# A change to a kernel

A Trainium2 kernel in raw Bass. Each change is traced through the code before it is run; then its result is given, and at the end why.

## The inputs

The reference program's inputs, by name, type and shape:

~~~text
x: float32 [64, 256, 256]
ctx_768: float32 [64, 120, 192]
L0_xattn_Wq: float32 [256, 256]
L0_xattn_Wk: float32 [192, 256]
L0_xattn_Wv: float32 [192, 256]
L0_xattn_Wo: float32 [256, 256]
L0_xattn_bo: float32 [256]
L0_ffn_ln1_g: float32 [256]
L0_ffn_ln1_b: float32 [256]
L0_ffn_w1: float32 [1024, 256]
L0_ffn_b1: float32 [1024]
L0_ffn_ln2_g: float32 [1024]
L0_ffn_ln2_b: float32 [1024]
L0_ffn_w2: float32 [256, 1024]
L0_ffn_b2: float32 [256]
~~~

## The kernel

This version passes the check below. Parts that the changes do not touch are left out, as marked.

~~~python
from contextlib import ExitStack
import numpy as np
import concourse.bass as bass
from concourse import mybir
P = 128
ALU = mybir.AluOpType
ACT = mybir.ActivationFunctionType
AX = mybir.AxisListType
F32 = mybir.dt.float32
F16 = mybir.dt.float16
BF16 = mybir.dt.bfloat16
HEADS = 8
LN_EPS = 1e-5
QMAX = 127.0
CLIP = 1e-5
MAGIC = 12582912.0
HALF_ONE = 1536.0
SUM_SCALE = 1.0 / 64.0
MAGIC_H = MAGIC + float(0x6600)
def live(b, n):
    return not isinstance(b, int) or 0 <= b < n
def after(eng, sem, count):
    if not (isinstance(count, int) and count <= 0):
        eng.wait_ge(sem, count)
def steps(eng, first, last, skew_first, skew_last, body, unroll=2, aside={}):
    skew_last -= (skew_last - skew_first) % unroll
    for i in range(first, skew_first):
        body(i, i % unroll)
        if i in aside:
            aside[i]()
    with eng.Fori(skew_first, skew_last - unroll + 1, unroll) as i:
        for n in range(unroll):
            body(i + n, n)
    for i in range(skew_last, last):
        body(i, i % unroll)
        if i in aside:
            aside[i]()
def xattn_ffn(nc, x, x_t, ctx_t_in, wq, wk, wv, wo, bo, ln1_g, ln1_b, w1, b1, ln2_g, ln2_b, w2, b2, out):
    NB, ROWS, D = x.shape
    KV = ctx_t_in.shape[3]
    F = w1.shape[2]
    T = ROWS // P
    C = D // P
# ... lines 44 to 48 left out
    NBIAS = 6
    b1_rows = nc.dram_tensor("b1_rows", [NBIAS, F], BF16, kind="Internal").ap()
    r_rows = nc.dram_tensor("r_rows", [NB, ROWS], F32, kind="Internal").ap()
    with ExitStack() as ctx:
        def sb(name, shape, dt=F32, scope=ctx):
            return scope.enter_context(nc.sbuf_tensor(name, shape, dt))
        def sem(name):
            return ctx.enter_context(nc.semaphore(name))
        banks = ctx.enter_context(nc.psum_tensor("banks", [P, 8, 512], F32))
        bank = [banks[:, n, :] for n in range(4)]
        pair_a = banks[:, 4:6, :]
        pair_b = banks[:, 6:8, :]
        ident_h = sb("ident_h", [P, P], F16)
        ident_b = sb("ident_b", [P, P], BF16)
# ... lines 63 to 70 left out
        head_sel = sb("head_sel", [P, T * C, KV], F16)
        wq_c = sb("wq_c", [P, C, D])
        wo_sb = sb("wo_sb", [P, C, D])
        w_kv = sb("w_kv", [P, 3, D])
        bo_bc = sb("bo_bc", [P, D])
        neg_half = sb("neg_half", [P, 2 * T])
# ... lines 77 to 92 stand in the diff
        s_sel = sem("s_sel")
        w_load = sem("w_load")
        b1_load = sem("b1_load")
        rows_load = sem("rows_load")
# ... lines 97 to 103 stand in the diff
        s_head = sem("s_head")
        wq_sum = sem("wq_sum")
        wq_centred = sem("wq_centred")
        mag_done = sem("mag_done")
# ... lines 108 to 132 left out
        sc_ps = sem("sc_ps")
        probs_done = sem("probs_done")
# ... lines 135 to 152 left out
        h_clipped = sem("h_clipped")
        h_scaled = sem("h_scaled")
# ... lines 155 to 160 stand in the diff
        o_p = bank[1].rearrange("p (c n) -> p c n", c=C)
        nmt_p = bank[1][:, 0:P // 2].bitcast(F16)
        proj = banks[:, 2:4, :]
        k_p = bank[2][:, 0:C * KV].rearrange("p (c n) -> p c n", c=C)
        v_p = bank[3][0:KV, 0:D]
# ... lines 166 to 189 left out
        w2_sum = sb("w2_sum", [P, D], BF16)
        neg_one = sb("neg_one", [P, P], F16)
# ... lines 192 to 222 stand in the diff
        g_maxed = sem("g_maxed")
        g_clipped = sem("g_clipped")
        gqs_done = sem("gqs_done")
        gdq_done = sem("gdq_done")
        gq_done = sem("gq_done")
        gt_ps = sem("gt_ps")
        gt_done = sem("gt_done")
# ... lines 230 to 235 stand in the diff
        x_sq = sb("x_sq", [P, 2, T, D], BF16, scope=early_mem)
        r_bc = sb("r_bc", [P, 2, ROWS], scope=early_mem)
        ctx_t = sb("ctx_t", [P, 2, 2, KV], scope=early_mem)
        w1_raw = sb("w1_raw", [P, C, F], scope=early_mem)
        w2_raw = sb("w2_raw", [P, FC, D], scope=early_mem)
# ... lines 241 to 256 stand in the diff
        k_t = sb("k_t", [P, 2, C, KV], scope=late_mem)
        v_sb = sb("v_sb", [KV, 4, D], scope=late_mem)
        o_raw = sb("o_raw", [P, 2, C, ROWS], scope=late_mem)
        late_mem.close()
        res = sb("res", [P, 4, T, D], scope=ffn_mem)
# ... lines 262 to 278 stand in the diff
            return min(b, NB) if isinstance(b, int) else b
        with nc.Block() as block:
            @block.sync
            def _(sp):
                def load_rows():
                    for dst, src in ((g1_bc, ln1_g), (b1n_bc, ln1_b), (b2_bc, b2)):
                        sp.dma_start(dst[:, :], src.rearrange("(a n) -> a n", a=1).to_broadcast([P, D])).then_inc(rows_load, 16)
                def load_bias():
                    sp.dma_start(b1_row[:, :], b1.rearrange("(a n) -> a n", a=1)).then_inc(b1_load, 16)
                def load_weight(n):
                    part = slice(n % 4 * F * C // 4, (n % 4 + 1) * F * C // 4)
                    raw, src = ((w1_raw, w1), (w2_raw, w2))[n // 4]
                    sp.dma_start(raw[:, :, :].rearrange("p a n -> p (a n)")[:, part],
                                 src.rearrange("p a n -> p (a n)")[:, part]).then_inc(w_load, 16)
                def store_bias():
                    sp.wait_ge(s_b1, 4)
                    for row, parts in ((0, 3), (3, 2), (5, 1)):
                        sp.dma_start(b1_rows[row:row + parts].rearrange("(a r) n -> a (r n)", a=1),
                                     b1_part[0:1, 0:parts, :].rearrange("a r n -> a (r n)")).then_inc(bias_stored, 16)
# ... lines 298 to 305 stand in the diff
                def load_gains():
                    sp.wait_ge(x_ssq, NB * T)
                    for dst, src in ((g2_bc, ln2_g), (b2n_bc, ln2_b)):
                        sp.wait_ge(kvq_ps, NB)
                        sp.dma_start(dst[:, :], src.rearrange("(a n) -> a n", a=1).to_broadcast([P, F])).then_inc(gains_loaded, 16)
                aside = {-3: load_last, 0: load_rows, W_STEP - 1: load_bias, W_STEP + 9: store_bias, W_STEP + 10: place_bias, NB - 1: load_gains}
                aside.update({W_STEP + n: (lambda n=n: load_weight(n)) for n in range(8)})
# ... lines 313 to 320 stand in the diff
                        sp.dma_start(ctx_t[:, q, :, :], ctx_t_in[b]).then_inc(ctx_loaded[q], 16)
                        after(sp, h_centred, b - 5)
                        sp.dma_start(xt[:, q, :, :], x_t[b]).then_inc(xt_loaded[q], 16)
                    b = i + 5
                    if live(b, NB):
                        after(sp, x_ssq, (b - 1) * T)
                        sp.dma_start(x_in[:, q, :, :], x[b].rearrange("(t p) n -> p t n", p=P)).then_inc(x_loaded[q], 16)
# ... lines 328 to 334 left out
                    if live(b, NB):
                        after(sp, x1_stored[r], (b - r) * 4)
                        sp.dma_start(xr[:, r, :, :], x[b].rearrange("(t p) n -> p t n", p=P)).then_inc(xr_loaded[r], 16)
                    b, r = i - 3, (n + 1) % 4
                    if live(b, NB):
                        sp.wait_ge(b2_done, b + 1)
                        sp.dma_start(out[b].rearrange("(t p) n -> p t n", p=P), xr[:, r, :, :]).then_inc(x1_stored[r], 16)
                    b = i + 3
# ... lines 343 to 349 stand in the diff
            @block.gpsimd
            def _(pool):
                for n, m in enumerate((ident_h, ident_b)):
                    pool.memset(m[:, :], 0.0).then_inc(s_id, 1)
# ... lines 354 to 362 stand in the diff
                pool.wait_ge(s_map, 3)
                pool.affine_select(out=head_map[:, :, :], in_=head_map[:, :, :], compare_op=ALU.not_equal, fill=1.0,
# ... lines 365 to 372 left out
                pool.wait_ge(s_const, N_CONST)
                def bias_here():
                    pool.wait_ge(s_load, 16 * 2)
                def round_weight(m):
# ... lines 377 to 386 stand in the diff
                    k = 5 * m
                    pool.wait_ge(scale_inv, m + 1)
                    pool.tensor_copy(bias_row[:, v, :, 0:3], h_inv[:, v, :].unsqueeze(3).to_broadcast([P, n, T, 3])).then_inc(split_chain, 1)
                    pool.wait_ge(split_chain, k + 1)
                    pool.tensor_tensor(h_res[:, v, :], h_inv[:, v, :], bias_row[:, v, :, 0], ALU.subtract).then_inc(split_chain, 1)
                    pool.wait_ge(split_chain, k + 2)
                    pool.tensor_copy(bias_row[:, v, :, 3:5], h_res[:, v, :].unsqueeze(3).to_broadcast([P, n, T, 2])).then_inc(split_chain, 1)
                    pool.wait_ge(split_chain, k + 3)
# ... lines 395 to 406 stand in the diff
                    pool.tensor_tensor(xr[:, r, :, :], xr[:, r, :, :], bo_bc[:, :].unsqueeze(1).to_broadcast([P, T, D]),
                                       ALU.add).then_inc(xr_done, 1)
                def add_b2(b, r):
                    pool.wait_ge(h_centred, b + 1)
                    pool.tensor_tensor(xr[:, r, :, :], xr[:, r, :, :], b2_bc[:, :].unsqueeze(1).to_broadcast([P, T, D]),
                                       ALU.add).then_inc(b2_done, 1)
# ... lines 413 to 420 left out
                def attn(i, n):
# ... lines 422 to 438 left out
                    if live(b, NB):
                        after(pool, h_affine, b - 1)
                        pool.wait_ge(f_ve_done, b + 1)
                        pool.tensor_tensor(f_r[:, p, :], f_ve[:, p, :], neg_half[:, 0:T], ALU.pow).then_inc(f_r_done, 1)
                    b = i - 3
                    if live(b, NB):
                        quantise(b, (n + 1) % 4)
# ... lines 446 to 480 stand in the diff
                    pool.tensor_tensor(f_r[:, m % 2, :], f_ve[:, m % 2, :], neg_half[:, 0:T], ALU.pow).then_inc(f_r_done, 1)
# ... lines 482 to 488 stand in the diff
                quantise(NB - 3, 1)
                add_b2(NB - 2, 2)
                ffn(1, 1)
                power(NB - 1, 3)
                quantise(NB - 2, 2)
# ... lines 494 to 505 stand in the diff
            def _(dve):
                dve.memset(ones[:, :], 1.0).then_inc(s_const, 1)
                dve.memset(neg_one[:, :], -HALF_ONE).then_inc(s_const, 1)
# ... lines 509 to 511 left out
                for c in range(C * T):
                    dve.memset(sum_sel[:, c, SR * c:SR * (c + 1)], SUM_SCALE).then_inc(s_const, 1)
# ... lines 514 to 541 left out
                def split_bias(n):
# ... lines 543 to 546 left out
                    else:
                        dve.wait_ge(s_b1, n)
                        dst = b1_row[:, :] if n == 1 else b1_part[:, 2, :]
                        dve.tensor_tensor(dst, b1_row[:, :], b1_part[:, n // 2, :], ALU.subtract).then_inc(s_b1, 1)
                def invert_scales(n):
                    v = slice(SPLIT[n], SPLIT[n + 1])
                    dve.wait_ge(hq_done, SPLIT[n + 1])
# ... lines 554 to 559 stand in the diff
                aside.update({W_STEP + 14 + n: (lambda n=n: clamp_weight(n)) for n in range(4)})
                aside.update({W_STEP + 4 + n: (lambda n=n: split_bias(n)) for n in range(4)})
                def attn(i, n):
                    p, q = n % 2, 1 - n % 2
                    r1, r2 = (n + 1) % 4, (n + 2) % 4
                    b = i - 2
                    if live(b, NB):
                        dve.wait_ge(xr_done, b + 1)
                        dve.wait_ge(y_ps, b + 1)
                        dve.tensor_tensor(xr[:, r2, :, :], y_p, xr[:, r2, :, :], ALU.add).then_inc(x1_done, 1)
# ... lines 570 to 592 left out
                    if live(b, NB):
# ... lines 594 to 597 left out
                        for t in range(T):
                            last = dve.scalar_tensor_tensor(out=h[:, r1, t, :], in0=h[:, r1, t, :],
# ... lines 600 to 626 left out
                    if live(b, NB):
                        after(dve, hq_cast, b - 3)
                        for t in range(T):
                            last = dve.scalar_tensor_tensor(out=h[:, r2, t, :], in0=xr[:, r2, t, :],
# ... lines 631 to 639 left out
                    if live(b, NB):
                        if not live(i - 2, NB):
                            dve.wait_ge(h_maxed, b + 1)
                            dve.tensor_scalar(h_cl[:, q, :], h_max[:, q, :], CLIP, 1.0 / QMAX,
                                              ALU.max, ALU.mult).then_inc(h_clipped, 1)
                        dve.wait_ge(h_clipped, b + 1)
                        dve.reciprocal(h_qs[:, q, :], h_cl[:, q, :]).then_inc(h_scaled, 1)
                    b = i + 2
                    if live(b, NB):
# ... lines 649 to 651 left out
                        dve.tensor_tensor(q_t[:, p, :, :].rearrange("p m (t n) -> p m t n", t=T),
# ... lines 653 to 681 stand in the diff
                    dve.tensor_tensor(xr[:, r, :, :], y_p, xr[:, r, :, :], ALU.add).then_inc(x1_done, 1)
                def invert(b, r):
# ... lines 684 to 686 left out
                    dve.reciprocal(inv_sum[:, p, :], sum_p).then_inc(inv_done, 1)
# ... lines 688 to 693 left out
                def weigh(b, r):
                    p = r % 2
                    dve.wait_ge(y_ps, b - 1)
                    dve.wait_ge(o_done, b + 1)
                    dve.wait_ge(spread_ps, b + 1)
                    dve.tensor_tensor(o_t[:, p, :, :], spread_p, o_raw[:, p, :, :], ALU.mult).then_inc(on_done, 1)
# ... lines 700 to 712 left out
                def centre_h(b, r):
                    p = r % 2
                    dve.wait_ge(hq_cast, b - 3)
                    for t in range(T):
                        last = dve.scalar_tensor_tensor(out=h[:, r, t, :], in0=xr[:, r, t, :],
# ... lines 718 to 720 left out
                def affine_h(b, r):
# ... lines 722 to 724 left out
                    for t in range(T):
                        last = dve.scalar_tensor_tensor(out=h[:, r, t, :], in0=h[:, r, t, :],
# ... lines 727 to 745 left out
                weigh(NB - 2, 2)
                dve.wait_ge(gains_loaded, 32)
                centre(0, 0)
                add_y(NB - 2, 2)
                ffn(0, 0, True)
                invert(NB - 1, 3)
# ... lines 752 to 769 stand in the diff
                act.dma_start(wq_sb[:, :, :], wq.rearrange("(c p) n -> p c n", p=P)).then_inc(wq_load, 16)
# ... lines 771 to 774 left out
                def place_weight(n):
                    m, part = n // 2, n % 2
                    raw, wt = ((w1_raw, w1_t), (w2_raw, w2_t))[m]
                    cols = slice(part * C * F // 2, (part + 1) * C * F // 2)
                    act.wait_ge(w_clamped, n + 1)
                    act.activation(wt[:, :, :].rearrange("p a n -> p (a n)")[:, cols],
                                   raw[:, :, :].rearrange("p a n -> p (a n)")[:, cols], ACT.Copy, bias=-MAGIC).then_inc(tern_done, 1)
# ... lines 782 to 788 stand in the diff
                    act.activation(o_raw[:, p, :, :], o_p, ACT.Copy).then_inc(o_done, 1)
                def high_half(b, p):
                    after(act, split_done, b - 1)
                    act.wait_ge(inv_done, b + 1)
                    act.activation(inv_hi[:, p, :], inv_sum[:, p, :], ACT.Copy).then_inc(hi_done, 1)
# ... lines 794 to 802 left out
                def attn(i, n):
# ... lines 804 to 808 left out
                    if live(b, NB):
# ... lines 810 to 814 left out
                        for t in range(T):
                            act.wait_ge(x_summed, b * T + t + 1)
                            act.activation(x_sq[:, p, t, :], x_in[:, p, t, :], ACT.Square, scale=-float(D),
                                           bias=x_sum[:, p, t:t + 1], accum_out=x_dev[:, p, t:t + 1]).then_inc(x_ssq, 1)
# ... lines 819 to 829 left out
                    if live(b, NB):
                        act.wait_ge(kvq_ps, b + 1)
                        act.wait_ge(q_done, b + 1)
                        act.activation(k_t[:, p, :, :], k_p, ACT.Copy).then_inc(k_done, 1)
                        after(act, o_ps, b - 3)
                        act.activation(v_sb[:, r, :], v_p, ACT.Copy).then_inc(v_done, 1)
                def deviation(b, t, p):
                    act.wait_ge(gelu_done, b * T + t + 1)
                    act.activation(g_dev[:, t, :], g[:, p, t, :], ACT.Square, scale=-float(F),
                                   bias=g_sum[:, p, t:t + 1], accum_out=g_ssq[:, p, t:t + 1]).then_inc(ssq_done, 1)
                def gelu(b, t, p):
                    act.wait_ge(u_ps, b * T + t + 1)
# ... lines 842 to 857 stand in the diff
                        after(act, y2_ps, b)
                        act.activation(g_t_words[:, t, :], gt_words[:, t, :], ACT.Copy).then_inc(gt_done, 1)
                def residual(b, t, r):
                    act.wait_ge(y2_ps, b + 1)
                    act.wait_ge(gdq_done, b + 1)
                    if t == 0:
                        after(act, stored[r], (b - r) * 4)
                    act.activation(res[:, r, t, :], y2_p[:, t, :], ACT.Copy, scale=g_dq[:, r, t:t + 1]).then_inc(out_done, 1)
                def ffn(j, n):
                    q = 1 - n % 2
# ... lines 868 to 890 stand in the diff
                cast_rows(NB - 5, 3)
# ... lines 892 to 894 left out
                gelu(0, 0, 0)
# ... lines 896 to 902 stand in the diff
                copy_o(NB - 1, 1)
                for t in range(T):
# ... lines 905 to 919 stand in the diff
                cast_rows(NB - 1, 3)
                steps(act, FFN_L0, FFN_END, FFN_L0, FFN_L1, ffn, 4)
            @block.tensor
            def _(pe):
                low, high = slice(0, HALF), slice(HALF, P)
                def strip(j):
                    return slice(32 * j, 32 * j + 32)
                pe.wait_ge(s_const, N_CONST)
# ... lines 928 to 947 left out
                def sum_weights():
# ... lines 949 to 951 left out
                    for f in range(FC):
# ... lines 953 to 990 stand in the diff
                        for t in range(T):
                            pe.wait_ge(gq_done, b * T + t + 1)
# ... lines 993 to 1000 stand in the diff
                        for t in range(T):
                            pe.wait_ge(gt_done, b * T + t + 1)
                            for f in range(FC):
                                pe.matmul(y2_p[:, t, :], g_t[:, t, f, :], w2_t[:, f, :],
                                          start=(t == 0 and f == 0), stop=False, skip_group_check=True)
                        pe.matmul(y2_p, neg_one[:, :], w2_sum[:, :].unsqueeze(1).to_broadcast([P, T, D]),
                                  start=False, stop=True, skip_group_check=True).then_inc(y2_ps, 1)
# ... lines 1008 to 1027 left out
                def sums(b, p):
                    after(pe, x1_done, b)
                    for c in range(C):
                        for t in range(T):
                            for j in range(HC):
                                last = pe.matmul(sum_p[strip(j), :], sum_sel[0:KV, c * T + t, :],
                                                 probs[:, p, j, c, t * P:(t + 1) * P],
                                                 start=(c == 0 and t == 0), stop=(c == C - 1 and t == T - 1),
                                                 skip_group_check=True)
# ... lines 1037 to 1050 left out
                def scores(b, p):
# ... lines 1052 to 1057 left out
                    for c in range(C):
                        for t in range(T):
                            for j in range(HC):
                                last = pe.matmul(sc_p[:, j, c, t * P:(t + 1) * P], head_sel[strip(j), t * C + c, :],
                                                 nm_t[strip(j), p, :], start=False, stop=(c == C - 1 and t == T - 1),
                                                 skip_group_check=True)
# ... lines 1064 to 1090 left out
                def attn(i, n):
# ... lines 1092 to 1109 left out
                steps(pe, A0, NB - 2, L0, L1, attn, 4, aside)
                maxima(NB - 1, 1)
                values(NB - 3, 1)
# ... lines 1113 to 1119 stand in the diff
                sum_weights()
                pe.wait_ge(probs_done, 4 * (NB - 1))
                scores(NB - 1, 1)
                values(NB - 2, 2)
                project(NB - 3, 1)
                pe.wait_ge(bias_load, 16 * HC)
# ... lines 1126 to 1145 stand in the diff
       "w2_t", "L0_ffn_b2"]
def laid_out(inputs):
# ... lines 1148 to 1150 left out
    turned = a["ctx_768"].transpose(0, 2, 1)
    rest = turned[:, P:, :]
    a["ctx_t"] = np.stack([turned[:, :P, :], np.concatenate([rest, rest], axis=1)], axis=2)
    for name, w in (("w1_t", a["L0_ffn_w1"]), ("w2_t", a["L0_ffn_w2"])):
        rows, cols = w.shape[1], w.shape[0]
# ... lines 1156 to 1171 left out
~~~

## The check

Each version is built for the chip and then run in the instruction-level simulator with its race detector on. The run must end, and the outputs must be finite and agree with the reference within bounds. A version can fail by a data race, a semaphore race, a deadlock, NaN or inf, wrong values, a read of memory that it has not written, or a refusal by the build. The simulator fills memory that was never written with NaN and refuses most reads of bytes that still belong to an earlier tile.

## Change 1, to the kernel above

~~~diff
--- before.py
+++ after.py
@@ -77,16 +77,16 @@
         w1_t = sb("w1_t", [P, C, F], BF16)
         w2_t = sb("w2_t", [P, FC, D], BF16)
         w_mean = sb("w_mean", [P, 2])
-        bias_mov = sb("bias_mov", [P, 512], BF16)
+        bias_mov = sb("bias_mov", [P, F], BF16)
         g1_bc = sb("g1_bc", [P, D])
         b1n_bc = sb("b1n_bc", [P, D])
         b2_bc = sb("b2_bc", [P, D])
         eps_t = sb("eps_t", [P, T])
         inv_d3 = sb("inv_d3", [P, T])
-        inv_f3 = sb("inv_f3", [P, 1])
-        hq = sb("hq", [P, NB, T, D], BF16)
+        hq = sb("hq", [P, 4, T, D], BF16)
+        h_t = sb("h_t", [P, NB, T * C, P], BF16)
         h_dq = sb("h_dq", [P, NB, T])
-        bias_row = sb("bias_row", [P, NB, T, NBIAS], BF16)
+        bias_row = sb("bias_row", [P, NB, T, 32], BF16)
         wq_load = sem("wq_load")
         s_load = sem("s_load")
         kv_load = sem("kv_load")
@@ -97,7 +97,6 @@
         bias_stored = sem("bias_stored")
         bias_load = sem("bias_load")
         b2_done = sem("b2_done")
-        strips_done = sem("strips_done")
         s_const = sem("s_const")
         s_id = sem("s_id")
         s_map = sem("s_map")
@@ -155,6 +154,7 @@
         hdq_done = sem("hdq_done")
         hq_done = sem("hq_done")
         hq_cast = sem("hq_cast")
+        turned = [sem(f"turned{r}") for r in range(4)]
         y_p = bank[0].rearrange("p (t n) -> p t n", t=T)
         sum_p = bank[0][:, 0:P]
         spread_p = bank[0].rearrange("p (c n) -> p c n", c=C)
@@ -192,31 +192,30 @@
         g_sum = sb("g_sum", [P, 2, T])
         g_nm = sb("g_nm", [P, 2, T])
         g_ssq = sb("g_ssq", [P, 2, T])
-        g_var = sb("g_var", [P, 2, T])
         g_ve = sb("g_ve", [P, 2, T])
         g_r = sb("g_r", [P, 2, T])
         g_max = sb("g_max", [P, 2, T])
-        g_cl = sb("g_cl", [P, 2, T])
+        g_cl = sb("g_cl", [P, 4, T])
         g_qs = sb("g_qs", [P, 2, T])
         g_dq = sb("g_dq", [P, 4, T])
         h_inv = sb("h_inv", [P, NB, T])
         h_res = sb("h_res", [P, NB, T])
         h_res2 = sb("h_res2", [P, NB, T])
         table = sb("table", [P, 1])
-        bias_strip = sb("bias_strip", [P, 2, T, F // 512, 32], BF16)
         gains_loaded = sem("gains_loaded")
         w2_summed = sem("w2_summed")
         w2s_ps = sem("w2s_ps")
         scale_done = sem("scale_done")
         scale_inv = sem("scale_inv")
         split_chain = sem("split_chain")
-        ht_ps = sem("ht_ps")
-        ht_done = sem("ht_done")
+        last_split = sem("last_split")
+        bt_ps = sem("bt_ps")
+        bt_done = sem("bt_done")
         u_ps = sem("u_ps")
         gelu_done = sem("gelu_done")
         gnm_done = sem("gnm_done")
         ssq_done = sem("ssq_done")
-        gr_chain = sem("gr_chain")
+        gve_done = sem("gve_done")
         gr_done = sem("gr_done")
         g_centred = sem("g_centred")
         g_affine = sem("g_affine")
@@ -230,6 +229,8 @@
         y2_ps = sem("y2_ps")
         out_done = sem("out_done")
         stored = [sem(f"stored{r}") for r in range(4)]
+        w_abs = sb("w_abs", [P, 2, 2])
+        w_inv = sb("w_inv", [P, 2])
         early_mem = ExitStack()
         x_in = sb("x_in", [P, 2, T, D], scope=early_mem)
         xt = sb("xt", [P, 2, C, ROWS], scope=early_mem)
@@ -241,16 +242,13 @@
         b1_row = sb("b1_row", [1, F], scope=early_mem)
         b1_part = sb("b1_part", [1, 3, F], BF16, scope=early_mem)
         wq_sb = sb("wq_sb", [P, C, D], scope=early_mem)
-        w_abs = sb("w_abs", [P, 2, 2], scope=early_mem)
-        w_inv = sb("w_inv", [P, 2], scope=early_mem)
         early_mem.close()
         ffn_mem = ctx.enter_context(ExitStack())
         g2_bc = sb("g2_bc", [P, F], scope=ffn_mem)
         b2n_bc = sb("b2n_bc", [P, F], scope=ffn_mem)
-        h_t = sb("h_t", [P, 2, T, C, P], BF16, scope=ffn_mem)
         bias_st = sb("bias_st", [P, 2, P], BF16, scope=ffn_mem)
         g = sb("g", [P, 2, T, F], scope=ffn_mem)
-        gn = sb("gn", [P, 2, T, F], scope=ffn_mem)
+        gn_low = sb("gn_low", [P, 2, T, F], scope=ffn_mem)
         late_mem = ExitStack()
         probs = sb("probs", [KV, 2, HC, C, ROWS], scope=late_mem)
         q_t = sb("q_t", [P, 2, C, ROWS], scope=late_mem)
@@ -262,17 +260,18 @@
         g_t = sb("g_t", [P, T, FC, P], F16, scope=ffn_mem)
         late_pad = sb("late_pad", [P, 1024], scope=ffn_mem)
         g_dev = sb("g_dev", [P, T, F], BF16, scope=ffn_mem)
-        gn_half = gn[:, :, :, :].bitcast(F16)
+        gn_high = sb("gn_high", [P, 2, T, F], scope=ffn_mem)
+        gn = [gn_low[:, 0, :, :], gn_low[:, 1, :, :], gn_high[:, 0, :, :], gn_high[:, 1, :, :]]
+        gn_half = [a.bitcast(F16) for a in gn]
         gt_p = banks[:, 0:T, :].bitcast(F16).rearrange("p t (f n) -> p t f n", n=P)
         gt_words = banks[:, 0:T, :]
         g_t_words = g_t[:, :, :, :].rearrange("p t f n -> p t (f n)").bitcast(F32)
         y2_p = bank[2].rearrange("p (t n) -> p t n", t=T)
-        ht_p = bank[3][:, 0:C * P].bitcast(BF16).rearrange("p (t c n) -> p t c n", t=T, c=C)
         biast_p = bank[3][:, 512 - P:512]
         u_p = [pair_a.rearrange("p a n -> p (a n)"), pair_b.rearrange("p a n -> p (a n)")]
         A0, L0, L1 = -5, 24, NB - 5
         FFN_L0, FFN_L1, FFN_END = 4, NB - 3, NB + 3
-        N_CONST = 7 + C * T
+        N_CONST = 6 + C * T
         SPLIT = (0, (NB - 12) // 2, NB - 12, NB)
         W_STEP = 4
         def left(b):
@@ -298,8 +297,7 @@
                 def place_bias():
                     sp.wait_ge(bias_stored, 16 * 3)
                     for k in range(HC):
-                        m = k % 2
-                        sp.dma_start(bias_mov[32 * k:32 * k + NBIAS, :], b1_rows[:, m * 512:(m + 1) * 512]).then_inc(bias_load, 16)
+                        sp.dma_start(bias_mov[32 * k:32 * k + NBIAS, :], b1_rows[:, :]).then_inc(bias_load, 16)
                 def load_last():
                     sp.dma_start(wo_sb[:, :, :], wo.rearrange("(c p) n -> p c n", p=P)).then_inc(s_load, 16)
                     sp.dma_start(bo_bc[:, :], bo.rearrange("(a n) -> a n", a=1).to_broadcast([P, D])).then_inc(s_load, 16)
@@ -313,8 +311,14 @@
                 def store_r(b, q):
                     sp.wait_ge(r_done, b + 1)
                     sp.dma_start(r_rows[b].rearrange("(p t) -> p t", t=T), x_r[:, q, :]).then_inc(r_stored[q], 16)
+                def turn_rows(b, r):
+                    sp.wait_ge(hq_cast, b + 1)
+                    sp.dma_start(h_t[:, b, :, :], hq[:, r, :, :].rearrange("p t n -> p (t n)"), transpose=True).then_inc(turned[r], 16)
                 def attn(i, n):
                     p, q = n % 2, 1 - n % 2
+                    b = i - 5
+                    if live(b, NB):
+                        turn_rows(b, (n + 3) % 4)
                     b = i + 3
                     if live(b, NB):
                         after(sp, q_done, b - 1)
@@ -343,7 +347,7 @@
                     if live(b, NB):
                         sp.wait_ge(r_stored[q], (b - q) * 8 + 16)
                         sp.dma_start(r_bc[:, q, :], r_rows[b].rearrange("(a n) -> a n", a=1).to_broadcast([P, ROWS])).then_inc(r_loaded[q], 16)
-                steps(sp, A0, NB + 3, L0, L1, attn, 4, aside)
+                steps(sp, A0, NB + 5, L0, L1, attn, 4, aside)
                 for r in range(4):
                     sp.wait_ge(x1_stored[r], NB * 4)
                 sp.wait_ge(bias_load, 16 * HC)
@@ -354,9 +358,9 @@
                     pool.wait_ge(s_id, 2 * n + 1)
                     pool.affine_select(out=m[:, :], in_=m[:, :], compare_op=ALU.not_equal, fill=1.0,
                                        base=0, pattern=[[-1, P]], channel_multiplier=1).then_inc(s_id, 1)
-                for m, value in ((neg_half, -0.5), (eps_t, LN_EPS), (inv_d3, 1.0 / D ** 3), (inv_f3, 1.0 / F ** 3)):
+                for m, value in ((neg_half, -0.5), (eps_t, LN_EPS), (inv_d3, 1.0 / D ** 3)):
                     pool.memset(m[:, :], value).then_inc(s_const, 1)
-                pool.memset(bias_strip[:, :, :, :, :], 0.0).then_inc(s_const, 1)
+                pool.memset(bias_row[:, :, :, :], 0.0).then_inc(s_const, 1)
                 pool.memset(head_map[:, :, :], 0.0).then_inc(s_map, 1)
                 pool.memset(part_sel[:, :], 0.0).then_inc(s_map, 1)
                 pool.memset(spread[:, :, :, :], 0.0).then_inc(s_map, 1)
@@ -377,10 +381,6 @@
                     raw = (w1_raw, w2_raw)[m]
                     pool.wait_ge(mean_done, 2)
                     pool.tensor_scalar(raw[:, :, :], raw[:, :, :], w_inv[:, m:m + 1], MAGIC, ALU.mult, ALU.add).then_inc(w_rounded, 1)
-                def fill_strips(b, p):
-                    after(pool, ht_ps, b - 1)
-                    pool.tensor_copy(bias_strip[:, p, :, :, 0:NBIAS],
-                                     bias_row[:, b, :, :].unsqueeze(2).to_broadcast([P, T, F // 512, NBIAS])).then_inc(strips_done, 1)
                 def split_scales(m):
                     v = slice(SPLIT[m], SPLIT[m + 1])
                     n = SPLIT[m + 1] - SPLIT[m]
@@ -395,12 +395,7 @@
                     pool.tensor_tensor(h_res2[:, v, :], h_res[:, v, :], bias_row[:, v, :, 3], ALU.subtract).then_inc(split_chain, 1)
                     pool.wait_ge(split_chain, k + 4)
                     pool.tensor_copy(bias_row[:, v, :, 5], h_res2[:, v, :]).then_inc(split_chain, 1)
-                def first_strips():
-                    split_scales(1)
-                    pool.wait_ge(split_chain, 10)
-                    fill_strips(0, 0)
-                    fill_strips(1, 1)
-                aside = {-1: bias_here, 1: lambda: pool.wait_ge(rows_load, 16 * 3), NB - 6: lambda: split_scales(0), NB - 5: first_strips}
+                aside = {-1: bias_here, 1: lambda: pool.wait_ge(rows_load, 16 * 3), NB - 6: lambda: split_scales(0), NB - 5: lambda: split_scales(1)}
                 aside.update({W_STEP + 13 + n: (lambda n=n: round_weight(n)) for n in range(2)})
                 def add_bo(b, r):
                     pool.wait_ge(xr_loaded[r], (b - r) * 4 + 16)
@@ -446,35 +441,24 @@
                 def ffn(j, n):
                     p, q = n % 2, 1 - n % 2
                     r3 = (n + 3) % 4
+                    b = j + 1
+                    if live(b, NB):
+                        pool.wait_ge(gve_done, b + 1)
+                        after(pool, gqs_done, j)
+                        after(pool, g_affine, j * T + T)
+                        pool.tensor_tensor(g_r[:, q, :], g_ve[:, q, :], neg_half[:, 0:T], ALU.pow).then_inc(gr_done, 1)
                     b = j - 1
                     if live(b, NB):
-                        pool.wait_ge(gqs_done, b + 1)
-                        if live(j, NB):
-                            pool.wait_ge(g_affine, j * T + T)
-                        after(pool, out_done, (b - 3) * T)
-                        pool.tensor_tensor(g_dq[:, r3, :], g_cl[:, q, :], w_mean[:, 1:2].to_broadcast([P, T]),
-                                           ALU.mult).then_inc(gdq_done, 1)
-                        for t in range(T):
-                            pool.tensor_scalar(gn[:, q, t, :], gn[:, q, t, :], g_qs[:, q, t:t + 1], MAGIC_H,
+                        if isinstance(j, int):
+                            pool.wait_ge(gqs_done, b + 1)
+                        for t in range(T):
+                            pool.tensor_scalar(gn[r3][:, t, :], gn[r3][:, t, :], g_qs[:, q, t:t + 1], MAGIC_H,
                                                ALU.mult, ALU.add).then_inc(gq_done, 1)
-                    b = j + 1
-                    if live(b, NB):
-                        pool.wait_ge(ssq_done, b * T + T)
-                        pool.tensor_tensor(g_var[:, q, :], g_ssq[:, q, :], inv_f3[:, 0:1].to_broadcast([P, T]),
-                                           ALU.mult).then_inc(gr_chain, 1)
-                        pool.wait_ge(gr_chain, b * 2 + 1)
-                        pool.tensor_tensor(g_ve[:, q, :], g_var[:, q, :], eps_t[:, :], ALU.add).then_inc(gr_chain, 1)
-                        after(pool, g_affine, j * T)
-                        pool.wait_ge(gr_chain, b * 2 + 2)
-                        pool.tensor_tensor(g_r[:, q, :], g_ve[:, q, :], neg_half[:, 0:T], ALU.pow).then_inc(gr_done, 1)
-                    b, r = j - 3, (n + 1) % 4
+                    b, r = j - 4, n
                     if live(b, NB):
                         pool.wait_ge(out_done, b * T + T)
                         pool.dma_start(out[b].rearrange("(t p) n -> p t n", p=P), res[:, r, :, :],
                                        accum_op=ALU.add).then_inc(stored[r], 16)
-                    b = j + 4
-                    if live(b, NB):
-                        fill_strips(b, p)
                 def power(b, m):
                     pool.wait_ge(h_affine, b - 1)
                     pool.wait_ge(f_ve_done, b + 1)
@@ -482,7 +466,6 @@
                 steps(pool, A0, NB, L0, L1, attn, 4, aside)
                 add_bo(NB - 1, 3)
                 add_b2(NB - 3, 1)
-                fill_strips(2, 0)
                 ffn(-1, 3)
                 power(NB - 2, 2)
                 ffn(0, 0)
@@ -494,12 +477,10 @@
                 add_b2(NB - 1, 3)
                 ffn(2, 2)
                 quantise(NB - 1, 3)
-                split_scales(2)
-                pool.wait_ge(split_chain, 15)
                 for r in range(4):
                     pool.wait_ge(x1_stored[r], NB * 4)
                 ffn(3, 3)
-                steps(pool, FFN_L0, FFN_END, FFN_L0, FFN_L1, ffn, 4)
+                steps(pool, FFN_L0, FFN_END + 1, FFN_L0, FFN_L1, ffn, 4)
                 for r in range(4):
                     pool.wait_ge(stored[r], NB * 4)
             @block.vector
@@ -554,6 +535,19 @@
                     dve.tensor_scalar(h_dq[:, v, :], h_dq[:, v, :], w_mean[:, 0:1], None, ALU.mult).then_inc(scale_done, 1)
                     dve.wait_ge(scale_done, n + 1)
                     dve.reciprocal(h_inv[:, v, :], h_dq[:, v, :]).then_inc(scale_inv, 1)
+                def split_last():
+                    v = slice(SPLIT[2], SPLIT[3])
+                    n = SPLIT[3] - SPLIT[2]
+                    dve.wait_ge(scale_inv, 3)
+                    dve.tensor_copy(bias_row[:, v, :, 0:3], h_inv[:, v, :].unsqueeze(3).to_broadcast([P, n, T, 3])).then_inc(last_split, 1)
+                    dve.wait_ge(last_split, 1)
+                    dve.tensor_tensor(h_res[:, v, :], h_inv[:, v, :], bias_row[:, v, :, 0], ALU.subtract).then_inc(last_split, 1)
+                    dve.wait_ge(last_split, 2)
+                    dve.tensor_copy(bias_row[:, v, :, 3:5], h_res[:, v, :].unsqueeze(3).to_broadcast([P, n, T, 2])).then_inc(last_split, 1)
+                    dve.wait_ge(last_split, 3)
+                    dve.tensor_tensor(h_res2[:, v, :], h_res[:, v, :], bias_row[:, v, :, 3], ALU.subtract).then_inc(last_split, 1)
+                    dve.wait_ge(last_split, 4)
+                    dve.tensor_copy(bias_row[:, v, :, 5], h_res2[:, v, :]).then_inc(last_split, 1)
                 aside = {1: rows_here, W_STEP + 12: mean_magnitude,
                          NB - 7: lambda: invert_scales(0), NB - 6: lambda: invert_scales(1)}
                 aside.update({W_STEP + 8 + n: (lambda n=n: magnitude(n)) for n in range(4)})
@@ -653,29 +647,31 @@
                                           q_p.rearrange("p m (t n) -> p m t n", t=T),
                                           r_bc[:, p, :].rearrange("p (n t) -> p t n", t=T).unsqueeze(1).to_broadcast([P, C, T, P]),
                                           ALU.mult).then_inc(q_done, 1)
-                def centre(j, p):
+                def centre(j, n):
+                    p = n % 2
                     dve.wait_ge(gnm_done, j + 1)
-                    after(dve, gt_ps, (j - 1) * T)
+                    after(dve, gt_ps, (j - 3) * T)
                     for t in range(T):
-                        dve.scalar_tensor_tensor(out=gn[:, p, t, :], in0=g[:, p, t, :], scalar=g_nm[:, p, t:t + 1],
+                        dve.scalar_tensor_tensor(out=gn[n][:, t, :], in0=g[:, p, t, :], scalar=g_nm[:, p, t:t + 1],
                                                  in1=g2_bc[:, :], op0=ALU.add, op1=ALU.mult).then_inc(g_centred, 1)
                 def ffn(j, n, centred=False):
-                    p, q = n % 2, 1 - n % 2
+                    p = n % 2
                     if not centred:
-                        centre(j, p)
+                        centre(j, n)
                     dve.wait_ge(gr_done, j + 1)
                     for t in range(T):
                         dve.wait_ge(g_centred, j * T + t + 1)
-                        dve.scalar_tensor_tensor(out=gn[:, p, t, :], in0=gn[:, p, t, :], scalar=g_r[:, p, t:t + 1],
+                        dve.scalar_tensor_tensor(out=gn[n][:, t, :], in0=gn[n][:, t, :], scalar=g_r[:, p, t:t + 1],
                                                  in1=b2n_bc[:, :], op0=ALU.mult, op1=ALU.add).then_inc(g_affine, 1)
                     dve.wait_ge(g_affine, j * T + T)
-                    dve.tensor_reduce(g_max[:, p, :], gn[:, p, :, :], AX.X, ALU.max,
+                    dve.tensor_reduce(g_max[:, p, :], gn[n][:, :, :], AX.X, ALU.max,
                                       apply_absolute_value=True).then_inc(g_maxed, 1)
                     dve.wait_ge(g_maxed, j + 1)
-                    dve.tensor_scalar(g_cl[:, p, :], g_max[:, p, :], CLIP, 1.0 / QMAX, ALU.max, ALU.mult).then_inc(g_clipped, 1)
+                    after(dve, gdq_done, j - 3)
+                    dve.tensor_scalar(g_cl[:, n, :], g_max[:, p, :], CLIP, 1.0 / QMAX, ALU.max, ALU.mult).then_inc(g_clipped, 1)
                     dve.wait_ge(g_clipped, j + 1)
                     after(dve, gq_done, (j - 1) * T)
-                    dve.reciprocal(g_qs[:, p, :], g_cl[:, p, :]).then_inc(gqs_done, 1)
+                    dve.reciprocal(g_qs[:, p, :], g_cl[:, n, :]).then_inc(gqs_done, 1)
                 def add_y(b, r):
                     dve.wait_ge(xr_done, b + 1)
                     dve.wait_ge(y_ps, b + 1)
@@ -752,18 +748,19 @@
                 statistics(NB - 2, 2)
                 split(NB - 1, 3)
                 affine_h(NB - 3, 1)
-                weigh(NB - 1, 3)
                 centre_h(NB - 2, 2)
                 centre(1, 1)
+                weigh(NB - 1, 3)
+                ffn(1, 1, True)
                 add_y(NB - 1, 3)
-                ffn(1, 1, True)
                 statistics(NB - 1, 3)
                 affine_h(NB - 2, 2)
                 centre_h(NB - 1, 3)
                 ffn(2, 2)
                 affine_h(NB - 1, 3)
+                ffn(3, 3)
                 invert_scales(2)
-                ffn(3, 3)
+                split_last()
                 steps(dve, FFN_L0, NB, FFN_L0, FFN_L1, ffn, 4)
             @block.scalar
             def _(act):
@@ -782,7 +779,8 @@
                 aside = {W_STEP + 15 + n: (lambda n=n: place_weight(n)) for n in range(4)}
                 def cast_rows(b, r):
                     act.wait_ge(hq_done, b + 1)
-                    act.activation(hq[:, b, :, :], h[:, r, :, :], ACT.Copy, bias=-MAGIC).then_inc(hq_cast, 1)
+                    after(act, turned[r], (b - r) * 4)
+                    act.activation(hq[:, r, :, :], h[:, r, :, :], ACT.Copy, bias=-MAGIC).then_inc(hq_cast, 1)
                 def copy_o(b, p):
                     after(act, on_done, b - 1)
                     act.wait_ge(o_ps, b + 1)
@@ -842,16 +840,20 @@
                     act.activation(g[:, p, t, :], u_p[t], ACT.Gelu, scale=h_dq[:, b, t:t + 1],
                                    accum_out=g_sum[:, p, t:t + 1]).then_inc(gelu_done, 1)
                 def deviations(b, p):
-                    after(act, gr_chain, (b - 1) * 2 + 1)
                     deviation(b, 0, p)
                     act.wait_ge(gelu_done, b * T + T)
                     act.activation(g_nm[:, p, :], g_sum[:, p, :], ACT.Copy, scale=-1.0 / F).then_inc(gnm_done, 1)
                     deviation(b, 1, p)
-                def rows_turned(b, p):
-                    act.wait_ge(ht_ps, b + 1)
-                    after(act, u_ps, (b - 1) * T)
-                    act.activation(h_t[:, p, :, :, :], ht_p, ACT.Copy)
-                    act.activation(bias_st[:, p, :], biast_p, ACT.Copy).then_inc(ht_done, 1)
+                    after(act, gr_done, b - 1)
+                    act.wait_ge(ssq_done, b * T + T)
+                    act.activation(g_ve[:, p, :], g_ssq[:, p, :], ACT.Copy, scale=1.0 / F ** 3, bias=LN_EPS).then_inc(gve_done, 1)
+                def bias_turned(b, p):
+                    act.wait_ge(bt_ps, b + 2)
+                    after(act, u_ps, (b - 2) * T)
+                    act.activation(bias_st[:, p, :], biast_p, ACT.Copy).then_inc(bt_done, 2)
+                def out_scale(b, r):
+                    act.wait_ge(g_clipped, b + 1)
+                    act.activation(g_dq[:, r, :], g_cl[:, r, :], ACT.Copy, scale=w_mean[:, 1:2]).then_inc(gdq_done, 1)
                 def gelus_turned(b):
                     for t in range(T):
                         act.wait_ge(gt_ps, b * T + t + 1)
@@ -868,23 +870,26 @@
                     b = j + 1
                     if live(b, NB):
                         after(act, g_centred, j * T)
-                    for t in range(T):
-                        if live(b, NB):
+                        for t in range(T):
                             gelu(b, t, q)
-                        if live(j - 2, NB):
-                            residual(j - 2, t, (n + 2) % 4)
-                    if live(b, NB):
                         deviations(b, q)
+                    b = j - 2
+                    if live(b, NB):
+                        out_scale(b, (n + 2) % 4)
+                    b = j - 3
+                    if live(b, NB):
+                        for t in range(T):
+                            residual(b, t, (n + 1) % 4)
                     b = j + 3
-                    if live(b, NB):
-                        rows_turned(b, q)
-                    b = j - 1
+                    if n % 2 == 1 and live(b, NB):
+                        bias_turned(b, n // 2)
+                    b = j - 2
                     if live(b, NB):
                         gelus_turned(b)
                 steps(act, A0, NB - 2, L0, L1, attn, 4, aside)
                 cast_rows(NB - 6, 2)
                 copy_o(NB - 3, 1)
-                rows_turned(0, 0)
+                bias_turned(0, 0)
                 copy_minima(NB - 1, 1)
                 high_half(NB - 3, 1)
                 exponentials(NB - 2, 0)
@@ -896,7 +901,7 @@
                 high_half(NB - 2, 0)
                 gelu(0, 1, 0)
                 deviations(0, 0)
-                rows_turned(1, 1)
+                bias_turned(2, 1)
                 act.wait_ge(w2s_ps, 1)
                 act.activation(w2_sum[:, :], y2_p[:, 0, :], ACT.Copy).then_inc(w2_summed, 1)
                 cast_rows(NB - 4, 0)
@@ -905,15 +910,12 @@
                     gelu(1, t, 1)
                 high_half(NB - 1, 1)
                 deviations(1, 1)
-                rows_turned(2, 0)
-                cast_rows(NB - 3, 1)
                 act.wait_ge(g_centred, T)
                 for t in range(T):
                     gelu(2, t, 0)
                 deviations(2, 0)
-                rows_turned(3, 1)
-                rows_turned(4, 0)
-                gelus_turned(0)
+                cast_rows(NB - 3, 1)
+                bias_turned(4, 0)
                 ffn(2, 2)
                 cast_rows(NB - 2, 2)
                 ffn(3, 3)
@@ -953,38 +955,31 @@
                         last = pe.matmul(y2_p[:, 0, :], ident_b[:, :], w2_t[:, f, :], start=(f == 0), stop=(f == FC - 1))
                     last.then_inc(w2s_ps, 1)
                 aside = {-1: row_maps, 0: last_loads, W_STEP + 12: sum_magnitudes}
-                def rows_up(b, p):
-                    pe.wait_ge(ht_done, b + 1)
+                def rows_up(b, n):
+                    pe.wait_ge(bt_done, b + 2 - n % 2)
+                    if isinstance(b, int) and b < 6:
+                        pe.wait_ge(turned[n], 16 * (b // 4) + 16)
                     for t in range(T):
                         after(pe, gelu_done, (b - 1) * T + t + 1)
                         for m in range(F // 512):
                             cols = slice(m * 512, (m + 1) * 512)
                             for c in range(C):
-                                pe.matmul(u_p[t][:, cols], h_t[:, p, t, c, :], w1_t[:, c, cols],
+                                pe.matmul(u_p[t][:, cols], h_t[:, b, t * C + c, :], w1_t[:, c, cols],
                                           start=(c == 0), stop=False, skip_group_check=True)
-                    for t in range(T):
-                        for m in range(F // 512):
-                            k = 32 * (2 * t + m)
-                            last = pe.matmul(u_p[t][:, m * 512:(m + 1) * 512], bias_st[k:k + NBIAS, p, :],
-                                             bias_mov[k:k + NBIAS, :], start=False, stop=True, skip_group_check=True)
+                    for m in range(F // 512):
+                        for t in range(T):
+                            k = 32 * (T * (n % 2) + t)
+                            cols = slice(m * 512, (m + 1) * 512)
+                            last = pe.matmul(u_p[t][:, cols], bias_st[k:k + NBIAS, n // 2, :],
+                                             bias_mov[k:k + NBIAS, cols], start=False, stop=True, skip_group_check=True)
                     last.then_inc(u_ps, T)
-                def turn_rows(b, p):
-                    after(pe, ht_done, b)
-                    for t in range(T):
-                        for c in range(C):
-                            pe.transpose(ht_p[:, t, c, :], hq[:, b, t, c * P:(c + 1) * P], ident_b[:, :])
-                    pe.wait_ge(strips_done, b + 1)
-                    pe.matmul(biast_p, bias_strip[:, p, :, :, :].rearrange("p t m n -> p (t m n)"), ident_b[:, :],
-                              start=True, stop=True).then_inc(ht_ps, 1)
+                def turn_bias(b):
+                    after(pe, bt_done, b)
+                    pe.matmul(biast_p, bias_row[:, bass.ds(b, 2), :, :].rearrange("p b t n -> p (b t n)"), ident_b[:, :],
+                              start=True, stop=True).then_inc(bt_ps, 2)
                 def ffn(j, n):
-                    p, q = n % 2, 1 - n % 2
-                    b = j + 2
-                    if live(b, NB):
-                        rows_up(b, p)
-                    b = j + 3
-                    if live(b, NB):
-                        turn_rows(b, q)
-                    b = j - 1
+                    r2 = (n + 2) % 4
+                    b = j - 2
                     if live(b, NB):
                         if isinstance(b, int) and b == 0:
                             pe.wait_ge(x1_done, NB)
@@ -993,8 +988,16 @@
                             after(pe, gt_done, (b - 1) * T + t + 1)
                             for f in range(FC):
                                 last = pe.transpose(gt_p[:, t, f, :],
-                                                    gn_half[:, q, t, 2 * f * P:2 * (f + 1) * P:2], ident_h[:, :])
+                                                    gn_half[r2][:, t, 2 * f * P:2 * (f + 1) * P:2], ident_h[:, :])
                             last.then_inc(gt_ps, 1)
+                    b = j + 2
+                    if live(b, NB):
+                        rows_up(b, r2)
+                    b = j + 3
+                    if n % 2 == 1 and live(b, NB):
+                        turn_bias(b)
+                    b = j - 2
+                    if live(b, NB):
                         after(pe, out_done, b * T)
                         if isinstance(b, int) and b == 0:
                             pe.wait_ge(w2_summed, 1)
@@ -1113,7 +1116,8 @@
                 sums(NB - 3, 1)
                 pe.wait_ge(v_done, NB)
                 pe.wait_ge(q_done, NB)
-                turn_rows(0, 0)
+                pe.wait_ge(split_chain, 10)
+                turn_bias(0)
                 turn_minima(NB - 1, 1)
                 scores(NB - 2, 0)
                 spread_inverses(NB - 3, 1)
@@ -1126,20 +1130,21 @@
                 pe.wait_ge(probs_done, 4 * NB)
                 rows_up(0, 0)
                 sums(NB - 2, 0)
-                turn_rows(1, 1)
+                turn_bias(2)
                 spread_inverses(NB - 2, 0)
                 project(NB - 2, 0)
                 values(NB - 1, 3)
                 sums(NB - 1, 1)
                 rows_up(1, 1)
-                turn_rows(2, 0)
+                rows_up(2, 2)
                 spread_inverses(NB - 1, 1)
                 project(NB - 1, 1)
-                rows_up(2, 0)
-                turn_rows(3, 1)
                 ffn(1, 1)
                 ffn(2, 2)
                 ffn(3, 3)
+                for r in range(4):
+                    pe.wait_ge(turned[r], NB * 4)
+                pe.wait_ge(last_split, 5)
                 steps(pe, FFN_L0, FFN_END, FFN_L0, FFN_L1, ffn, 4)
 INS = ["x", "x_t", "ctx_t", "L0_xattn_Wq", "L0_xattn_Wk", "L0_xattn_Wv", "L0_xattn_Wo", "L0_xattn_bo",
        "L0_ffn_ln1_g", "L0_ffn_ln1_b", "w1_t", "L0_ffn_b1", "L0_ffn_ln2_g", "L0_ffn_ln2_b",
~~~

### Trace

1. Hunks in order.
- Allocations: `bias_mov` becomes [P,F], `hq` has 4 slots, `h_t` becomes persistent per block, `bias_row` is widened to 32 columns.
- Semaphores and buffers: `strips_done`, `ht_ps`, `ht_done`, `gr_chain` go. `turned[4]`, `last_split`, `bt_ps`, `bt_done`, `gve_done` come. `g_cl` has 4 slots. `w_abs`, `w_inv` leave early memory.
- `gn` becomes four slots in `gn_low` and `gn_high`; `ht_p` is removed; N_CONST is 6+C*T.
- SP: one `bias_mov` load per strip, plus `turn_rows` (DMA transpose) at i-5, run to NB+5.
- Pool: strips, variance and g_dq leave; rounding and stores are re-timed.
- DVE: `split_last`, `centre`/`ffn` by slot, tail reordered.
- ACT: `g_ve`, `bias_turned`, `out_scale`, later residual and turn.
- PE: `turn_bias` per pair, gelu transposes at j-2 placed first, tail waits on `turned` and `last_split`.

2. Shapes. `y_p` in one bank gives T*D=512; `u_p` as a bank pair gives F=1024; T=2, C=2, D=256, HC=4. The visible s_const increments are three pool constants, the `bias_row` memset, `ones`, `neg_one` and C*T selectors: 6+C*T, equal to N_CONST.

3. Does the early overlay break? The ffn side is g2 4K, b2n 4K, bias_st 0.5K, g 16K, gn_low 16K, so late memory starts at 40.5K instead of 42.5K. The early side is x_in 4K, xt 4K, x_sq 2K, r_bc 2K, ctx_t 16*KV bytes, raw weights 16K, b1_row 4K, b1_part 6K, wq_sb 2K. With KV from 64 to 128, b1_part ends at 39K to 40K, below 40.5K. Only the tail of wq_sb meets `probs`. It is read to form `wq_c`, which queries and scores follow. `w_abs`/`w_inv`, needed near step 18, have moved out.

4. bias_st now lies on x_sq. `turn_bias(0)` follows `pe.wait_ge(q_done, NB)`, and q needs r, which follows the last Square. `bias_turned(0,0)` waits `bt_ps` 2, so the overlap is ordered. g covers r_bc, ctx_t and raw weights; gelu(0) waits `u_ps`, behind the same PE waits.

5. Late overlay: res 8K, g_t 4K, late_pad 4K lie on probs (16K), g_dev on q_t, gn_high on k_t, v_sb, o_raw. The first gn_high write is centre(2,2). DVE has by then run `add_y(NB-1,3)`, waiting `y_ps` NB. That follows project(NB-1), weigh and values(NB-1), so all three readers are finished. The full space total cannot be formed because allocations are left out; growth remains a risk.

6. DMA transpose. The source `hq[:, r, :, :]` is [128,512] bf16 and the destination is [128,4,128] in SBUF. The Trainium skill's DMA page requires HWDGE, two-byte data, an SBUF destination, partitions a multiple of 16, 32-byte alignment. SP and these shapes meet that. All printed transposes are on SP, so no second transposing stream appears. Block index t*C+c matches `h_t[:, b, t * C + c, :]`. How the builder treats this 3-D destination is not shown.

7. hq slots. At SP iteration i, b=i-5 has slot (n+3)%4, correct. ACT waits `turned[r] >= (b-r)*4`: for b=9, r=1 it is 32, blocks 1 and 5 done. For NB-3 it is 16*(NB-4)/4. PE waits 16*(b//4)+16 for b below 6, then NB*4 on all four before block 6. SP ends at i=NB+4, turning NB-1.

8. Bias pairs. turn_bias(b) produces 128 rows at 32*(2*(b%2)+t). rows_up uses k=32*(T*(n%2)+t) and slot n//2. At n=1, b=j+3 has slot 0; at n=3 slot 1. The prologue calls (0,0), (2,1), (4,0) agree. `bt_ps` after pair b is b+2; an odd block waits b+1. Reuse waits `u_ps` (b-2)*T, which covers rows_up(b-3). PE waits `bt_done` b before rewriting bank 3, so no bank clash between ACT and PE there.

9. bias_row writers. Pool fills blocks below NB-12 with split_chain 10, and PE waits 10. DVE fills the last twelve; PE waits `last_split` 5 before FFN_L0. Printed early turns reach b=6, with NB-12 well above it. Columns 6 to 31 come from the memset. All `bias_mov` strips now hold all F columns.

10. gn slots. centre(j) waits `gt_ps` (j-3)*T, so block j-4 has been transposed: j=4 waits 2, j=NB-1 waits (NB-4)*2. Pool rounds j-1 in slot (n+3)%4 after `gqs_done` j; the dynamic case gets it from `after(pool, gqs_done, j)`, the integer case explicitly. `g_qs` reuse waits `gq_done` (j-1)*T. `g_cl` reuse waits `gdq_done` j-3, the copy of j-4.

11. Removed variance chain: ACT waits `ssq_done` b*T+T, then writes g_ve; `gr_done` b-1 frees its slot. Pool waits `gve_done` b+1; g_r is protected by `g_affine`. Immediate scale and bias on Copy are legal.

12. Does the steady order close? PE at j transposes j-2, rounded by pool at j-1. rows_up(j+2) needs gelu(j+1), first on ACT at j. ACT then does residual(j-3), whose y2 came from PE j-1, then turns bias and gelus. PE's y2(j-2) waits out_done (j-2)*T, already supplied. No cycle.

13. Tail. rows_up(2) before project(NB-1) needs gelu(1), which ACT reaches after copy_o(NB-1), supplied by values(NB-1) earlier. DVE ffn(1) needs gr_done 2 from pool ffn(0). Pool ffn(1) needs gve 3 from ACT deviations(2), ahead of cast_rows(NB-3). quantise(NB-3) precedes pool ffn(1). PE's turned wait needs cast_rows(NB-1), which follows ACT ffn(3); PE ffn(3) already fed that. DVE ffn(3) needs gr_done 4 from pool ffn(2), so last_split follows.

14. x1 stores: SP NB+2 turns NB-3 before storing NB-1. That cast needs neither pool ffn(3) nor x1_stored, so pool's wait before ffn(3) closes. Final stores: pool j=NB+3 takes NB-1, whose residual is ACT j=NB+2. Slot r=n matches j-4.

15. No fault is found on the printed lines. The riskiest new access is the slotted hq and its transpose into h_t. It is closed by `after(act, turned[r], (b - r) * 4)` and PE's waits on `turned`. Remaining doubt is the unformed space total and transpose acceptance; the forecast is a pass.

Verdict before the run: it passes the check (chance of passing: 77 in 100).

### Result

The version passed the check. It also gave the right result on a Trainium2 chip.

## Why change 1 passed

A near version failed with a data race:

~~~text
RaceCondition: Single-core race (core 0)
WRITE(w_abs) without proper synchronization with prior op WRITE(probs) which is Activation instruction #196, but this WRITE is only synchronized with Activation instructions through #195.
Prior Instruction I-4040 : ACT Activation wait:S[sc_ps]>=13 out=[dt.float32@probs_set:[[4096, 120], [1, 512]]] in=[dt.float32@banks_set+2048:[[4096, 120], [1, 512]], 0, 0.1767766952966369, 0] func=ActivationFunctionType.Exp  update:S[probs_done]++1
[cut]
~~~

From that version to this one:

~~~diff
--- before.py
+++ after.py
@@ -230,4 +230,6 @@
         out_done = sem("out_done")
         stored = [sem(f"stored{r}") for r in range(4)]
+        w_abs = sb("w_abs", [P, 2, 2])
+        w_inv = sb("w_inv", [P, 2])
         early_mem = ExitStack()
         x_in = sb("x_in", [P, 2, T, D], scope=early_mem)
@@ -241,6 +243,4 @@
         b1_part = sb("b1_part", [1, 3, F], BF16, scope=early_mem)
         wq_sb = sb("wq_sb", [P, C, D], scope=early_mem)
-        w_abs = sb("w_abs", [P, 2, 2], scope=early_mem)
-        w_inv = sb("w_inv", [P, 2], scope=early_mem)
         early_mem.close()
         ffn_mem = ctx.enter_context(ExitStack())
~~~

The easiest thing to break was the overlay. Moving `h_t` out of `ffn_mem` pulls `late_mem` down. With 120 KV rows (the message's count), `g2_bc`, `b2n_bc`, `bias_st`, `g` and `gn_low` take 4096+4096+512+16384+16384 = 41472 bytes, so `probs` starts at 41472. It started at 43520 before. The early buffers end with `b1_part` at 40832 and `wq_sb` at 42880.

In the near version `w_abs` (16 bytes) and `w_inv` (8) followed, from 42880 on, inside `probs`. They are used around trips 12 to 18 by `magnitude`, `mean_magnitude` and `round_weight`, while ACT is already writing `probs`. The message shows this: WRITE(w_abs) meets WRITE(probs) by Activation #196, ordered only through #195.

Two lines keep this version right: `w_abs = sb("w_abs", [P, 2, 2])` and `w_inv = sb("w_inv", [P, 2])`, placed before `early_mem` with no scope. In the kernel before the change the pair also lay in early memory, but 43520 is above both. The rule, from the code and the message: buffers sharing an address need every pair of uses ordered in which at least one is a write. The last 1408 bytes of `wq_sb` still share with `probs`; its reader is left out, and the clean race check covers it.

The trace in hindsight. Step 3 decided it: it placed late memory at 40.5K, saw only the tail of `wq_sb` under `probs`, and named the move of `w_abs` and `w_inv`. The bounds 39K to 40K for `b1_part` hold; the real end is 40832.

Step 12 is false in "already supplied": `out_done` (j-2)*T comes from residual(j-3), which ACT issues in the same trip j, after gelu(j+1). PE may have to wait. There is still no cycle: that residual waits for y2 from PE trip j-1, for the `gdq_done` that ACT's own `out_scale` gave in trip j-1, and for the store of block j-7, and the gelu(j+1) ahead of it needs rows_up(j+1), also from PE trip j-1.

Step 3 rested on left-out lines for the read of `wq_sb`, and steps 5 and 6 left open the space total and the builder's view of the transpose destination. The result settles all three.

To carry over. When a buffer leaves one of two overlaid scopes, recompute where every later buffer starts, and check each early buffer still in use against what now covers it, down to the smallest at the end.
